# A change to a kernel

A Trainium2 kernel in Tile for eight cores. Each change is traced through the code before it is run; then its result is given, and at the end why.

## The inputs

From the reference program:

~~~python
kernel_name = 'mk_decoder_postln_d1_seqx_r8_bbb4d6'
~~~

The reference program's inputs, by name, type and shape, before any split over the cores:

~~~text
x: bfloat16 [16, 128, 128]
ctx_1024: bfloat16 [16, 128, 128]
L0_attn_ln_gamma: bfloat16 [128]
L0_attn_ln_beta: bfloat16 [128]
L0_attn_w_qkv: bfloat16 [128, 3072]
L0_attn_w_out: bfloat16 [1024, 128]
L0_attn_b_out: bfloat16 [128]
L0_ffn_gate_w: bfloat16 [128, 8]
L0_ffn_gate_b: bfloat16 [8]
L0_ffn_w1: bfloat16 [8, 128, 512]
L0_ffn_b1: bfloat16 [8, 512]
L0_ffn_w2: bfloat16 [8, 512, 128]
L0_ffn_b2: bfloat16 [8, 128]
L0_ffn_ln_g: bfloat16 [128]
L0_ffn_ln_b: bfloat16 [128]
~~~

## The kernel

This version passes the check below. Lines that stand in the diff are not repeated here, as marked.

~~~python
# ... lines 1 to 7 stand in the diff
FH = mybir.dt.float16
ALU = mybir.AluOpType
# ... lines 10 to 24 stand in the diff
    cos = np.tile(np.cos(ang).T, (4, 1))
    sin = np.tile(np.sin(ang).T, (4, 1))
    sel = np.zeros((128, 4, 128), np.float32)
    for j in range(4):
        for c in range(4):
# ... lines 30 to 342 stand in the diff
~~~

## The check

Each version is built for the chip and then run in the instruction-level simulator with its race detector on. The run must end, and the outputs must be finite and agree with the reference within bounds. A version can fail by a data race, a semaphore race, a deadlock, NaN or inf, wrong values, a read of memory that it has not written, or a refusal by the build. The simulator fills memory that was never written with NaN and refuses most reads of bytes that still belong to an earlier tile. Tile gives a tile its slot at its first write; tiles of one tag take their slots in the order in which the code first writes them, while other ready work may be reordered; a deadlock over slots is found when the kernel is built. The race detector takes semaphore waits and drains, with what follows from them, as order. Queue order serves between TensorE's matmuls and transposes, except in the row-tile case below; on another engine it does not order a compute instruction's write after an earlier compute instruction's read, whatever the distance. It also counts as data races, when nothing orders them, two engines on one PSUM bank and 32-partition quadrant, reads included; two matmuls from different row tiles of one tiling mode into one bank and quadrant; and two Pool instructions in which different Q7 cores both read or both write the same 16 partitions, the cores being counted from each operand's start partition. A wait on an engine's compute instruction covers its earlier compute instructions. Most reads of SBUF or PSUM bytes last written under another tensor's name are refused, padding included.

## Change 1, to the kernel above

~~~diff
--- before.py
+++ after.py
@@ -1,7 +1,7 @@
 import numpy as np
 import ml_dtypes
 from concourse import bass, mybir
-from concourse.libnrt import ArmIdentity, logical_to_physical_core_id
+from concourse.libnrt import ArmIdentity
 from concourse.kernels.custom_comms.operand import get_peer_info
 F32 = mybir.dt.float32
 BF = mybir.dt.bfloat16
@@ -10,15 +10,16 @@
 ACT = mybir.ActivationFunctionType
 AX = mybir.AxisListType
 PSUM = bass.MemoryType.PSUM
+ENG = mybir.EngineType
 H, HD, D, T, NB, E, F = 16, 64, 128, 128, 2, 8, 512
 EPS = 1e-5
 TEMP = 0.9
+SC2 = float(D**-0.5)
 def input_shard_spec():
     ax = ("core_a", "core_b", "hbm")
     return {"x": (ax, None, None), "ctx_1024": (ax, None, None)}
 def _constants():
     bf = ml_dtypes.bfloat16
-    ident = np.eye(128, dtype=np.float32)
     half = HD // 2
     inv = 1.0 / 10000.0 ** (np.arange(0, HD, 2, dtype=np.float32) / HD)
     ang = np.arange(T, dtype=np.float32)[:, None] * inv[None, :]
@@ -30,313 +31,446 @@
             sel[32 * j + c, c, :] = 1.0
     row0 = np.zeros((128, 128), np.float32)
     row0[0, :] = 1.0
-    pack = np.concatenate([ident, cos, sin, row0, sel.reshape(128, 512)], axis=1)
-    mask = np.triu(np.ones((T, T), np.float32), k=1) * np.float32(-1e10)
-    packf = np.concatenate([ident, mask], axis=1).astype(np.float32)
-    return pack.astype(bf), packf
+    cs = np.concatenate([cos, sin], axis=1).astype(np.float16)
+    sr = np.concatenate([row0, sel.reshape(128, 512)], axis=1).astype(bf)
+    mask = (np.triu(np.ones((T, T), np.float32), k=1) * np.float32(-1e10)).astype(np.float32)
+    return cs, sr, mask
 def kernel(tc, ins, outs):
     ins = {k: v[:] for k, v in ins.items()}
     nc = tc.nc
     out = outs[0][:]
-    x, ctx = ins["x"], ins["ctx_1024"]
     V, S, G, P, Q = nc.vector, nc.scalar, nc.gpsimd, nc.tensor, nc.sync
-    pack_np, packf_np = _constants()
-    pack_d = nc.inline_tensor(pack_np, name="cpack")
-    packf_d = nc.inline_tensor(packf_np, name="cpackf")
+    cs_np, sr_np, mask_np = _constants()
+    cs_d = nc.inline_tensor(cs_np, name="ccs")
+    sr_d = nc.inline_tensor(sr_np, name="csr")
+    mask_d = nc.inline_tensor(mask_np, name="cmask")
     with tc.sbuf_pool(name="sb", bufs=1) as sb, tc.tile_pool(
         name="ps", bufs=1, space=PSUM
-    ) as ps, tc.sbuf_pool(name="wk", bufs=2) as wk:
+    ) as ps, tc.sbuf_pool(name="wk", bufs=2) as wk, tc.manual_schedule():
+        def rt(shape, dt, name):
+            return ps.tile(shape, dt, name=name, tag="r", bufs=4)
+        def xt(shape, dt, name):
+            return ps.tile(shape, dt, name=name, tag="x", bufs=4)
         x_sb = sb.tile([128, NB, D], BF, name="x_sb")
-        Q.dma_start(out=x_sb[:], in_=x.rearrange("b t d -> t b d"))
+        Q.dma_start(out=x_sb[:], in_=ins["x"].rearrange("b t d -> t b d"))
         gcol = sb.tile([128, 2], BF, name="gcol")
         S.dma_start(out=gcol[:, 0:1], in_=ins["L0_attn_ln_gamma"].unsqueeze(1))
         S.dma_start(out=gcol[:, 1:2], in_=ins["L0_attn_ln_beta"].unsqueeze(1))
-        pack = sb.tile([128, 1024], BF, name="pack")
-        S.dma_start(out=pack[:], in_=pack_d[:])
-        wqkv = sb.tile([128, 3072], BF, name="wqkv")
+        wqkv = [sb.tile([128, 1024], BF, name=f"wqkv{i}") for i in range(3)]
         wq_d = ins["L0_attn_w_qkv"]
-        for i in range(3):
-            Q.dma_start(out=wqkv[:, 1024 * i : 1024 * (i + 1)], in_=wq_d[:, 1024 * i : 1024 * (i + 1)])
-        ident = pack[:, 0:128]
-        cos = pack[:, 128:256]
-        sin = pack[:, 256:384]
-        row0 = pack[:, 384:512]
-        sel = pack[:, 512:1024].rearrange("p (c k) -> p c k", c=4)
-        wout = sb.tile([128, 8, 128], BF, name="wout")
-        Q.dma_start(out=wout[:], in_=ins["L0_attn_w_out"].rearrange("(p c) d -> p c d", c=8))
-        packf = sb.tile([128, 256], F32, name="packf")
-        Q.dma_start(out=packf[:], in_=packf_d[:])
-        identf = packf[:, 0:128]
-        mask = packf[:, 128:256]
+        for i in range(2):
+            Q.dma_start(out=wqkv[i][:], in_=wq_d[:, 1024 * i : 1024 * (i + 1)])
+        csn = sb.tile([128, 256], FH, name="csn")
+        S.dma_start(out=csn[:], in_=cs_d[:])
+        cos, sin = csn[:, 0:128], csn[:, 128:256]
+        Q.dma_start(out=wqkv[2][:], in_=wq_d[:, 2048:3072])
+        sr = sb.tile([128, 640], BF, name="sr")
+        Q.dma_start(out=sr[:], in_=sr_d[:])
+        row0 = sr[:, 0:128]
+        sel = sr[:, 128:640].rearrange("p (c k) -> p c k", c=4)
         ctx_sb = sb.tile([128, NB, D], BF, name="ctx_sb")
-        Q.dma_start(out=ctx_sb[:], in_=ctx.rearrange("b t d -> t b d"))
-        bout = sb.tile([128, 128], BF, name="bout")
-        b2r = sb.tile([128, E * D], BF, name="b2r")
-        G.memset(bout[:], 0.0)
-        G.memset(b2r[:], 0.0)
-        Q.dma_start(out=bout[0:1, :], in_=ins["L0_attn_b_out"].unsqueeze(0))
-        Q.dma_start(out=b2r[0:1, :], in_=ins["L0_ffn_b2"].rearrange("e d -> (e d)").unsqueeze(0))
-        gw = sb.tile([128, E], BF, name="gw")
-        Q.dma_start(out=gw[:], in_=ins["L0_ffn_gate_w"])
-        bc = sb.tile([128, 264], BF, name="bc")
-        Q.dma_start(out=bc[:, 0:8], in_=ins["L0_ffn_gate_b"].partition_broadcast(128))
-        Q.dma_start(out=bc[:, 8:136], in_=ins["L0_ffn_ln_g"].partition_broadcast(128))
-        Q.dma_start(out=bc[:, 136:264], in_=ins["L0_ffn_ln_b"].partition_broadcast(128))
-        gb, lng, lnb = bc[:, 0:8], bc[:, 8:136], bc[:, 136:264]
+        Q.dma_start(out=ctx_sb[:], in_=ins["ctx_1024"].rearrange("b t d -> t b d"))
+        identf = sb.tile([128, 128], F32, name="identf")
+        G.memset(identf[:], 0.0)
+        G.affine_select(
+            out=identf[:], in_=identf[:], compare_op=ALU.not_equal, fill=1.0, base=0, pattern=[[-1, 128]], channel_multiplier=1
+        )
+        epst = sb.tile([128, 1], F32, name="epst")
+        V.memset(epst[:], EPS)
+        mhalf = sb.tile([128, 1], F32, name="mhalf")
+        V.memset(mhalf[:], -0.5)
+        identh = sb.tile([128, 128], FH, name="identh")
+        V.tensor_copy(identh[:], identf[:])
+        identb = sb.tile([128, 128], BF, name="identb")
+        V.tensor_copy(identb[:], identf[:])
+        S.preload_act_table_set("natural_log_exp_and_others")
+        rows = sb.tile([128, 128 + E * D], BF, name="rows")
+        G.memset(rows[:], 0.0)
+        bout, b2r = rows[:, 0:128], rows[:, 128 : 128 + E * D]
+        nm = [sb.tile([128, 4, 32], BF, name=f"nm{b}") for b in range(NB)]
+        vsb = [sb.tile([128, H, HD + 1], FH, name=f"vsb{b}") for b in range(NB)]
+        x2p = [sb.tile([128, D], FH, name=f"x2p{b}") for b in range(NB)]
+        for b in range(NB):
+            G.memset(nm[b][:], 0.0)
+            G.memset(vsb[b][:, :, HD : HD + 1], 1.0)
+            G.memset(x2p[b][:, 0:1], 1.0)
+        w1r = sb.tile([128, E, F], BF, name="w1r")
+        G.memset(w1r[0:1], 0.0)
+        wout = sb.tile([128, 4, 2, D], BF, name="wout")
+        wo = ins["L0_attn_w_out"].rearrange("(i u j p) d -> u p j i d", i=2, u=2, j=4)
         w1 = sb.tile([128, E, F], BF, name="w1")
         w2 = sb.tile([128, E, 4, D], BF, name="w2")
-        for i in range(2):
-            Q.dma_start(out=w1[:, 4 * i : 4 * i + 4, :], in_=ins["L0_ffn_w1"][4 * i : 4 * i + 4].rearrange("e d f -> d e f"))
-            Q.dma_start(
-                out=w2[:, 4 * i : 4 * i + 4],
-                in_=ins["L0_ffn_w2"][4 * i : 4 * i + 4].rearrange("e (p c) d -> p e c d", c=4),
-            )
-        b1c = sb.tile([128, E, 4], BF, name="b1c")
-        Q.dma_start(out=b1c[:], in_=ins["L0_ffn_b1"].rearrange("e (p c) -> p e c", c=4))
-        b1f = sb.tile([128, E, 4], F32, name="b1f")
-        G.tensor_copy(out=b1f[:], in_=b1c[:])
-        gwf = sb.tile([128, E], F32, name="gwf")
-        G.tensor_copy(out=gwf[:], in_=gw[:])
-        identh = sb.tile([128, 128], FH, name="identh")
-        G.tensor_copy(out=identh[:], in_=identf)
-        gath = sb.tile([128, 8, NB, D], BF, name="gath")
-        G.memset(gath[:], 0.0)
-        nm = sb.tile([128, NB, 4, 32], BF, name="nm")
-        G.memset(nm[:], 0.0)
-        vsb = sb.tile([128, NB, H, HD + 1], BF, name="vsb")
-        G.memset(vsb[:, :, :, HD : HD + 1], 1.0)
-        epst = sb.tile([128, 1], F32, name="epst")
-        V.memset(epst[:], EPS)
-        S.preload_act_table_set("natural_log_exp_and_others")
-        def rstd_of(mv, name):
-            l = wk.tile([128, 1], F32, name=name + "l", tag="rl")
-            r = wk.tile([128, 1], F32, name=name + "r", tag="rr")
-            S.activation(l[:], mv[:, 1:2], ACT.Ln, bias=epst[:, 0:1])
-            S.activation(r[:], l[:], ACT.Exp, scale=-0.5)
-            return r
+        gw = sb.tile([128, E], BF, name="gw")
+        bc = sb.tile([128, 264], BF, name="bc")
+        maskt = sb.tile([128, 128], F32, name="maskt")
+        def loads2():
+            for u in range(2):
+                for i in range(2):
+                    Q.dma_start(out=wout[64 * u : 64 * u + 64, :, i, :], in_=wo[u, :, :, i, :])
+            Q.dma_start(out=rows[0:1, 0:128], in_=ins["L0_attn_b_out"].unsqueeze(0))
+            Q.dma_start(out=maskt[:], in_=mask_d[:])
+            for i in range(2):
+                es = slice(4 * i, 4 * i + 4)
+                Q.dma_start(out=w1[1:128, es, :], in_=ins["L0_ffn_w1"][es, 1:128].rearrange("e d f -> d e f"))
+                Q.dma_start(out=w1r[1:128, es, :], in_=ins["L0_ffn_w1"][es, 0].unsqueeze(0).broadcast_to([127, 4, F]))
+                if i == 0:
+                    Q.dma_start(out=w1[0:1], in_=ins["L0_ffn_b1"].unsqueeze(0))
+            Q.dma_start(out=gw[:], in_=ins["L0_ffn_gate_w"])
+            Q.dma_start(out=bc[:, 0:8], in_=ins["L0_ffn_gate_b"].partition_broadcast(128))
+            Q.dma_start(out=rows[0:1, 128:], in_=ins["L0_ffn_b2"].rearrange("e d -> (e d)").unsqueeze(0))
+            for i in range(2):
+                es = slice(4 * i, 4 * i + 4)
+                Q.dma_start(out=w2[:, es], in_=ins["L0_ffn_w2"][es].rearrange("e (p c) d -> p e c d", c=4))
+            Q.dma_start(out=bc[:, 8:136], in_=ins["L0_ffn_ln_g"].partition_broadcast(128))
+            Q.dma_start(out=bc[:, 136:264], in_=ins["L0_ffn_ln_b"].partition_broadcast(128))
+        loads2()
+        gb, lng, lnb = bc[:, 0:8], bc[:, 8:136], bc[:, 136:264]
         def stats(src, name):
-            st = wk.tile([128, 6], F32, name=name + "st", tag="st")
-            mv = wk.tile([128, 2], F32, name=name + "mv", tag="mv")
+            st = wk.tile([128, 6], F32, name=name + "st", tag="st", bufs=4)
+            mv = wk.tile([128, 2], F32, name=name + "mv", tag="mv", bufs=4)
             V.bn_stats(st[:], src)
             V.bn_aggr(mv[:], st[:])
             return mv
-        xnT = sb.tile([128, NB, T], BF, name="xnT")
+        def rstd(mv, name, pool=False):
+            l = wk.tile([128, 1], F32, name=name + "l", tag="rl", bufs=4)
+            r = wk.tile([128, 1], F32, name=name + "r", tag="rr", bufs=4)
+            if pool:
+                V.tensor_scalar(l[:], mv[:, 1:2], EPS, None, ALU.add)
+                G.tensor_tensor(r[:], l[:], mhalf[:], ALU.pow)
+            else:
+                S.activation(l[:], mv[:, 1:2], ACT.Ln, bias=epst[:, 0:1])
+                S.activation(r[:], l[:], ACT.Exp, scale=-0.5)
+            return r
+        xnT = [sb.tile([128, T], FH, name=f"xnT{b}") for b in range(NB)]
+        wp = [sb.tile([128, 2, 16, 32], BF, name=f"wp{i}") for i in range(2)]
+        def wperm(i):
+            V.tensor_copy(wp[i][:], wqkv[i][:].rearrange("p (h t f) -> p t h f", t=2, f=32))
+        mvs = [stats(x_sb[:, b, :], f"a{b}") for b in range(NB)]
+        rss = [rstd(mvs[b], f"a{b}") for b in range(NB)]
         for b in range(NB):
-            mv = stats(x_sb[:, b, :], f"a{b}")
-            r = rstd_of(mv, f"a{b}")
-            xn = wk.tile([128, D], BF, name="xn")
-            V.tensor_scalar(xn[:], x_sb[:, b, :], mv[:, 0:1], r[:, 0:1], ALU.subtract, ALU.mult)
-            pt = ps.tile([128, T], BF, name="xt_ps", tag="small", bufs=2)
-            P.transpose(pt[:], xn[:], ident)
-            V.tensor_scalar(xnT[:, b, :], pt[:], gcol[:, 0:1], gcol[:, 1:2], ALU.mult, ALU.add)
-        ctxT = sb.tile([128, NB, T], BF, name="ctxT")
-        for b in range(NB):
-            pt = ps.tile([128, T], BF, name="ct_ps", tag="small", bufs=2)
-            P.transpose(pt[:], ctx_sb[:, b, :], ident)
-            S.copy(ctxT[:, b, :], pt[:])
-        rot = sb.tile([128, 2, 2, NB, 4, T], BF, name="rot")
-        for i in range(2):
-            raws = []
-            wp = sb.tile([128, 2, 16, 32], BF, name=f"wp{i}")
-            V.tensor_copy(
-                wp[:], wqkv[:, 1024 * i : 1024 * (i + 1)].rearrange("p (h t f) -> p t h f", t=2, f=32)
-            )
+            xn = wk.tile([128, D], FH, name="xn")
+            V.tensor_scalar(xn[:], x_sb[:, b, :], mvs[b][:, 0:1], rss[b][:, 0:1], ALU.subtract, ALU.mult)
+            pt_ = rt([128, T], FH, "xt_ps")
+            P.transpose(pt_[:], xn[:], identh[:])
+            V.tensor_scalar(xnT[b][:], pt_[:], gcol[:, 0:1], gcol[:, 1:2], ALU.mult, ALU.add)
+            wperm(b)
+        raw = {}
+        rot = {}
+        def qk(b, i):
             for t in range(2):
-                raw = sb.tile([128, NB, 4, T], BF, name=f"raw{i}{t}")
-                for cc in range(2):
-                    pq = ps.tile([128, 2, NB, T], F32, name="pq", tag="mid", bufs=2)
-                    for c2 in range(2):
-                        c = 2 * cc + c2
-                        P.matmul(
-                            pq[:, c2], lhsT=wp[:, t, 4 * c : 4 * c + 4, :].rearrange('p h f -> p (h f)'), rhs=xnT[:], start=True, stop=True
-                        )
-                    S.copy(raw[:, :, 2 * cc : 2 * cc + 2, :], pq[:].rearrange("p c b t -> p b c t"))
-                raws.append(raw)
-            for b in range(NB):
-                sh = [128, 4, T]
-                cb = cos.unsqueeze(1).broadcast_to(sh)
-                sb_ = sin.unsqueeze(1).broadcast_to(sh)
-                m = [wk.tile(sh, BF, name=f"rp{z}") for z in range(4)]
-                V.tensor_tensor(m[0][:], raws[0][:, b], cb, ALU.mult)
-                V.tensor_tensor(m[1][:], raws[1][:, b], sb_, ALU.mult)
-                V.tensor_tensor(rot[:, i, 0, b], m[0][:], m[1][:], ALU.subtract)
-                (G if i else V).tensor_tensor(m[2][:], raws[1][:, b], cb, ALU.mult)
-                V.tensor_tensor(m[3][:], raws[0][:, b], sb_, ALU.mult)
-                V.tensor_tensor(rot[:, i, 1, b], m[2][:], m[3][:], ALU.add)
-        for b in range(NB):
+                raw[b, i, t] = sb.tile([128, 4, T], FH, name=f"raw{b}{i}{t}")
+                pq = rt([128, 4, T], F32, "pq")
+                for c in range(4):
+                    P.matmul(
+                        pq[:, c], lhsT=wp[i][:, t, 4 * c : 4 * c + 4, :].rearrange("p h f -> p (h f)"), rhs=xnT[b][:],
+                        start=True, stop=True, skip_group_check=True,
+                    )
+                S.copy(raw[b, i, t][:], pq[:])
+        def rope(b, i, npool):
+            sh = [128, 4, T]
+            cb = cos.unsqueeze(1).broadcast_to(sh)
+            sb_ = sin.unsqueeze(1).broadcast_to(sh)
+            r = [sb.tile(sh, FH, name=f"rot{b}{i}{t}") for t in range(2)]
+            rot[b, i] = r
+            m = [wk.tile(sh, FH, name=f"rp{z}", bufs=4) for z in range(4)]
+            e = [V, V, V, V]
+            for z in range(npool):
+                e[3 - z] = G
+            r0, r1 = raw[b, i, 0][:], raw[b, i, 1][:]
+            e[3].tensor_tensor(m[3][:], r0, sb_, ALU.mult)
+            e[0].tensor_tensor(m[0][:], r0, cb, ALU.mult)
+            e[1].tensor_tensor(m[1][:], r1, sb_, ALU.mult)
+            V.tensor_tensor(r[0][:], m[0][:], m[1][:], ALU.subtract)
+            e[2].tensor_tensor(m[2][:], r1, cb, ALU.mult)
+            V.tensor_tensor(r[1][:], m[2][:], m[3][:], ALU.add)
+        def vproj(b):
             for i in range(2):
-                pv = ps.tile([128, 8, HD], F32, name="pv", tag="mid", bufs=2)
-                P.matmul(pv[:], lhsT=xnT[:, b, :], rhs=wqkv[:, 2048 + 512 * i : 2560 + 512 * i], start=True, stop=True)
-                S.copy(vsb[:, b, 8 * i : 8 * i + 8, 0:HD], pv[:])
-        x1 = sb.tile([128, NB, D], F32, name="x1")
-        x2 = sb.tile([128, NB, D], F32, name="x2")
-        x2h = sb.tile([128, NB, T], FH, name="x2h")
-        x2l = sb.tile([128, NB, T], F32, name="x2l")
-        gate = sb.tile([128, NB, E], F32, name="gate")
-        for b in range(NB):
-            sp = ps.tile([128, 4, 4, T], F32, name="sp", tag="big")
+                pv = rt([128, 8, HD], F32, "pv")
+                P.matmul(pv[:], lhsT=xnT[b][:], rhs=wqkv[2][:, 512 * i : 512 * i + 512], start=True, stop=True)
+                S.copy(vsb[b][:, 8 * i : 8 * i + 8, 0:HD], pv[:])
+        ctxT = [sb.tile([128, T], FH, name=f"ctxT{b}") for b in range(NB)]
+        def ctxprep(b):
+            mv = stats(ctx_sb[:, b, :], f"cx{b}")
+            cc_ = wk.tile([128, D], FH, name="cc_")
+            V.tensor_scalar(cc_[:], ctx_sb[:, b, :], mv[:, 0:1], None, ALU.subtract)
+            p_ = rt([128, T], FH, "ct_ps")
+            P.transpose(p_[:], cc_[:], identh[:])
+            S.copy(ctxT[b][:], p_[:])
+        spj = {}
+        def scores(b):
+            for j in range(4):
+                spj[b, j] = xt([128, 4, T], F32, f"sp{j}")
             for c in range(4):
                 for t in range(2):
                     for j in range(4):
                         r = slice(32 * j, 32 * j + 32)
                         P.matmul(
-                            sp[:, j, c, :], lhsT=rot[r, 0, t, b, c, :], rhs=rot[r, 1, t, b, c, :],
+                            spj[b, j][:, c, :], lhsT=rot[b, 0][t][r, c, :], rhs=rot[b, 1][t][r, c, :],
                             start=(t == 0), stop=(t == 1), skip_group_check=True,
                         )
-            V.tensor_reduce(nm[:, b, :, 0:4], sp[:], AX.X, ALU.max, negate=True)
-            nt_ps = ps.tile([128, T], BF, name="nt_ps", tag="small", bufs=2)
-            P.transpose(nt_ps[:], nm[:, b].rearrange("p j c -> p (j c)"), ident)
-            nmT = wk.tile([128, T], BF, name="nmT")
-            V.tensor_copy(nmT[:], nt_ps[:])
-            stp = ps.tile([128, 4, 4, T], F32, name="stp", tag="big")
+        def rowmax(b, j):
+            V.tensor_reduce(nm[b][:, j, 0:4], spj[b, j][:], AX.X, ALU.max, negate=True)
+        nmT = [sb.tile([128, T], BF, name=f"nmT{b}") for b in range(NB)]
+        def nmt(b):
+            p_ = rt([128, T], BF, "nt_ps")
+            P.transpose(p_[:], nm[b][:].rearrange("p j c -> p (j c)"), identb[:])
+            S.copy(nmT[b][:], p_[:])
+        pt = {}
+        def scoresT(b):
+            st = [xt([128, 4, T], F32, f"st{j}") for j in range(4)]
             for c in range(4):
                 for t in range(3):
                     for j in range(4):
                         r = slice(32 * j, 32 * j + 32)
                         if t < 2:
-                            lh, rh = rot[r, 1, t, b, c, :], rot[r, 0, t, b, c, :]
+                            lh, rh = rot[b, 1][t][r, c, :], rot[b, 0][t][r, c, :]
                         else:
-                            lh, rh = sel[r, c, :], nmT[r, :]
-                        P.matmul(stp[:, j, c, :], lhsT=lh, rhs=rh, start=(t == 0), stop=(t == 2), skip_group_check=True)
-            pt = wk.tile([128, 4, 4, T], BF, name="pt")
+                            lh, rh = sel[r, c, :], nmT[b][r, :]
+                        P.matmul(st[j][:, c, :], lhsT=lh, rhs=rh, start=(t == 0), stop=(t == 2), skip_group_check=True)
             for j in range(4):
-                S.activation(pt[:, j], stp[:, j], ACT.Exp, scale=HD**-0.5)
-            osb = wk.tile([128, 8, 128], BF, name="osb")
-            op = ps.tile([128, 4, 512], F32, name="op", tag="big")
-            ov = op[:, :, 0 : 4 * (HD + 1)].rearrange("p g (h d) -> p g h d", d=HD + 1)
-            for h in range(H):
-                P.matmul(ov[:, h // 4, h % 4, :], lhsT=pt[:, h % 4, h // 4, :], rhs=vsb[:, b, h, :], start=True, stop=True)
-            rs = wk.tile([128, 4, 4], F32, name="rs")
-            V.reciprocal(rs[:], ov[:, :, :, HD])
-            for g in range(4):
-                V.tensor_tensor(
-                    osb[:, :, 32 * g : 32 * g + 32].rearrange("p c (h e) -> p h e c", e=8),
-                    ov[:, g, :, 0:HD].rearrange("p h (e c) -> p h e c", c=8),
-                    rs[:, g, :].unsqueeze(2).unsqueeze(3).broadcast_to([128, 4, 8, 8]),
-                    ALU.mult,
-                )
-            ot_ps = ps.tile([128, 8, T], BF, name="ot_ps", tag="small", bufs=2)
-            for c in range(8):
-                P.transpose(ot_ps[:, c, :], osb[:, c, :], ident)
-            ot = wk.tile([128, 8, T], BF, name="ot")
-            S.copy(ot[:], ot_ps[:])
-            ap = ps.tile([128, D], F32, name="ap", tag="small", bufs=2)
-            P.matmul(ap[:], lhsT=row0, rhs=bout[:], start=True, stop=False)
-            P.matmul(ap[:], lhsT=ident, rhs=x_sb[:, b, :], start=False, stop=False)
-            for c in range(8):
-                P.matmul(ap[:], lhsT=ot[:, c, :], rhs=wout[:, c, :], start=False, stop=(c == 7))
+                pt[b, j] = sb.tile([128, 4, T], FH, name=f"pt{b}{j}")
+                S.activation(pt[b, j][:], st[j][:], ACT.Exp, scale=HD**-0.5)
+        osb = {}
+        def av(b, j):
+            op = rt([128, 4, HD + 1], F32, "op")
+            for c in range(4):
+                P.matmul(op[:, c, :], lhsT=pt[b, j][:, c, :], rhs=vsb[b][:, 4 * c + j, :], start=True, stop=True, skip_group_check=True)
+            rs = wk.tile([128, 4], F32, name="rs")
+            V.reciprocal(rs[:], op[:, :, HD])
+            osb[b, j] = sb.tile([128, 4, HD], FH, name=f"osb{b}{j}")
+            V.tensor_tensor(osb[b, j][:], op[:, :, 0:HD], rs[:].unsqueeze(2).broadcast_to([128, 4, HD]), ALU.mult)
+        ot = {}
+        def otr(b, j):
+            p_ = rt([128, 2, T], FH, "ot_ps")
+            for i in range(2):
+                P.transpose(p_[:, i, :], osb[b, j][:, 2 * i : 2 * i + 2, :].rearrange("p h d -> p (h d)"), identh[:])
+            ot[b, j] = sb.tile([128, 2, T], FH, name=f"ot{b}{j}")
+            S.copy(ot[b, j][:], p_[:])
+        x1 = [sb.tile([128, D], F32, name=f"x1{b}") for b in range(NB)]
+        x2 = [sb.tile([128, D], F32, name=f"x2{b}") for b in range(NB)]
+        x2T = [sb.tile([128, T], FH, name=f"x2T{b}") for b in range(NB)]
+        x2b = [sb.tile([128, D], F32, name=f"x2b{b}") for b in range(NB)]
+        gate = [sb.tile([128, E], F32, name=f"gate{b}") for b in range(NB)]
+        gwf = sb.tile([128, E], F32, name="gwf")
+        def proj_a(b):
+            at = rt([128, D], F32, "at_ps")
+            P.matmul(at[:], lhsT=bout, rhs=row0, start=True, stop=False)
+            P.matmul(at[:], lhsT=x_sb[:, b, :], rhs=identb[:], start=False, stop=False)
+            ap = rt([128, D], F32, "ap")
+            P.matmul(ap[:], lhsT=row0, rhs=bout, start=True, stop=False)
+            P.matmul(ap[:], lhsT=identb[:], rhs=x_sb[:, b, :], start=False, stop=False)
+            return at, ap
+        def xattn(b, at, ap, pool, tanh):
+            for j in range(4):
+                for i in range(2):
+                    last = j == 3 and i == 1
+                    P.matmul(at[:], lhsT=wout[:, j, i, :], rhs=ot[b, j][:, i, :], start=False, stop=last)
+                    P.matmul(ap[:], lhsT=ot[b, j][:, i, :], rhs=wout[:, j, i, :], start=False, stop=last)
+            qT = wk.tile([128, T], FH, name="qT")
+            S.copy(qT[:], at[:])
             mv = stats(ap[:], f"b{b}")
-            r = rstd_of(mv, f"b{b}")
-            V.tensor_scalar(x1[:, b, :], ap[:], mv[:, 0:1], r[:, 0:1], ALU.subtract, ALU.mult)
-            qt_ps = ps.tile([128, T], F32, name="qt_ps", tag="small", bufs=2)
-            P.transpose(qt_ps[:], x1[:, b, :], identf)
-            qT = wk.tile([128, T], FH, name="qT")
-            V.tensor_copy(qT[:], qt_ps[:])
-            s2 = ps.tile([128, T], F32, name="s2", tag="small", bufs=2)
-            P.matmul(s2[:], lhsT=qT[:], rhs=ctxT[:, b, :], start=True, stop=True)
+            r = rstd(mv, f"b{b}", pool)
+            s2 = rt([128, T], F32, "s2")
+            P.matmul(s2[:], lhsT=qT[:], rhs=ctxT[b][:], start=True, stop=True)
+            yield
             ns = wk.tile([128, T], F32, name="ns")
-            nmx = wk.tile([128, 1], F32, name="nmx")
-            c = float(D**-0.5)
-            V.tensor_tensor(ns[:], s2[:], mask, ALU.add)
-            V.tensor_reduce(nmx[:], ns[:], AX.X, ALU.max, negate=True)
-            V.tensor_scalar(ns[:], ns[:], nmx[:, 0:1], None, ALU.add)
+            mx = wk.tile([128, 1], F32, name="mx")
+            V.tensor_tensor_reduce(ns[:], s2[:], maskt[:], SC2, -3.0e38, ALU.add, ALU.max, mx[:])
+            nb = wk.tile([128, 1], F32, name="nb")
+            V.tensor_scalar(nb[:], mx[:], r[:, 0:1], -1.0, ALU.mult, ALU.mult)
             pb = wk.tile([128, T], FH, name="pb")
             rsum = wk.tile([128, 1], F32, name="rsum")
-            S.activation(pb[:], ns[:], ACT.Exp, scale=c, accum_out=rsum[:])
+            S.activation(pb[:], ns[:], ACT.Exp, scale=r[:, 0:1], bias=nb[:, 0:1], accum_out=rsum[:])
+            V.tensor_scalar(x1[b][:], ap[:], mv[:, 0:1], r[:, 0:1], ALU.subtract, ALU.mult)
+            pT_ps = rt([128, T], FH, "pT_ps")
+            P.transpose(pT_ps[:], pb[:], identh[:])
+            yield
             rr = wk.tile([128, 1], F32, name="rr2")
             V.reciprocal(rr[:], rsum[:])
-            pT_ps = ps.tile([128, T], FH, name="pT_ps", tag="small", bufs=2)
-            P.transpose(pT_ps[:], pb[:], identh[:])
             pT = wk.tile([128, T], FH, name="pT")
             V.tensor_copy(pT[:], pT_ps[:])
-            o2 = ps.tile([128, D], F32, name="o2", tag="small", bufs=2)
+            o2 = rt([128, D], F32, "o2")
             P.matmul(o2[:], lhsT=pT[:], rhs=ctx_sb[:, b, :], start=True, stop=True)
+            yield
             y = wk.tile([128, D], F32, name="y")
-            V.scalar_tensor_tensor(y[:], o2[:], rr[:, 0:1], x1[:, b, :], ALU.mult, ALU.add)
+            V.scalar_tensor_tensor(y[:], o2[:], rr[:, 0:1], x1[b][:], ALU.mult, ALU.add)
             mv = stats(y[:], f"c{b}")
-            r = rstd_of(mv, f"c{b}")
-            V.tensor_scalar(x2[:, b, :], y[:], mv[:, 0:1], r[:, 0:1], ALU.subtract, ALU.mult)
-            xt = ps.tile([128, T], F32, name="x2t_ps", tag="small", bufs=2)
-            P.transpose(xt[:], x2[:, b, :], identf)
-            S.copy(x2h[:, b, :], xt[:])
-            V.tensor_copy(x2l[:, b, :], xt[:])
-        for b in range(NB):
-            lg = ps.tile([128, E], F32, name="lg", tag="small", bufs=2)
-            P.matmul(lg[:], lhsT=x2l[:, b, :], rhs=gwf[:], start=True, stop=True)
+            r = rstd(mv, f"c{b}", pool)
+            yield
+            V.tensor_scalar(x2p[b][:, 1:D], y[:, 1:D], mv[:, 0:1], r[:, 0:1], ALU.subtract, ALU.mult)
+            xp = rt([128, T], FH, "xp")
+            P.transpose(xp[:], x2p[b][:], identh[:])
+            V.tensor_scalar(x2[b][:], y[:], mv[:, 0:1], r[:, 0:1], ALU.subtract, ALU.mult)
+            V.tensor_copy(x2T[b][:], xp[:])
+            xf = rt([128, T], F32, "xf")
+            P.transpose(xf[:], x2[b][:], identf[:])
+            G.tensor_tensor(x2b[b][:], x2[b][:], lnb, ALU.add)
+            yield
+            xfs = wk.tile([128, T], F32, name="xfs")
+            V.tensor_copy(xfs[:], xf[:])
+            lg = rt([128, E], F32, "lg")
+            P.matmul(lg[:], lhsT=xfs[:], rhs=gwf[:], start=True, stop=True)
+            yield
             l = wk.tile([128, E], F32, name="l")
             V.tensor_tensor(l[:], lg[:], gb, ALU.add)
             m8 = wk.tile([128, 8], F32, name="m8")
             V.max(m8[:], l[:])
-            nb = wk.tile([128, 1], F32, name="nb")
+            nb = wk.tile([128, 1], F32, name="gnb")
             V.tensor_scalar(nb[:], m8[:, 0:1], m8[:, 1:2], -0.5 / TEMP, ALU.add, ALU.mult)
             th = wk.tile([128, E], F32, name="th")
             S.activation(th[:], l[:], ACT.Tanh, scale=1.0 / TEMP, bias=nb[:, 0:1])
+            yield
             V.tensor_scalar(th[:], th[:], 0.5, 0.5, ALU.mult, ALU.add)
-            V.scalar_tensor_tensor(gate[:, b, :], l[:], m8[:, 1:2], th[:], ALU.is_ge, ALU.mult)
-        acc = [None, None]
-        yall = ps.tile([128, 2, NB, 4, D], F32, name="yall", tag="big")
-        for g in range(2):
-            ye = [yall[:, g, b] for b in range(NB)]
-            for b in range(NB):
-                P.matmul(ye[b], lhsT=row0, rhs=b2r[:, 512 * g : 512 * g + 512], start=True, stop=False, skip_group_check=True)
-            for e4 in range(4):
-                e = 4 * g + e4
-                hT = wk.tile([128, 4, NB, T], BF, name="hT")
-                for cc in range(2):
-                    hp = ps.tile([128, 2, NB, T], F32, name="hp", tag="mid", bufs=2)
-                    for c2 in range(2):
-                        c = 2 * cc + c2
-                        P.matmul(
-                            hp[:, c2], lhsT=w1[:, e, :].rearrange("p (f c) -> p c f", c=4)[:, c, :], rhs=x2h[:],
-                            start=True, stop=True,
-                        )
-                        S.activation(hT[:, c], hp[:, c2], ACT.Gelu, bias=b1f[:, e, c : c + 1])
-                for b in range(NB):
-                    for c in range(4):
-                        P.matmul(
-                            ye[b][:, e4, :], lhsT=hT[:, c, b, :], rhs=w2[:, e, c, :], start=False, stop=(c == 3),
-                            skip_group_check=True,
-                        )
-            for b in range(NB):
-                for e4 in range(4):
-                    e = 4 * g + e4
-                    a = wk.tile([128, D], F32, name=f"acc{b}")
-                    if acc[b] is None:
-                        V.tensor_scalar(a[:], ye[b][:, e4, :], gate[:, b, e : e + 1], None, ALU.mult)
-                    else:
-                        V.scalar_tensor_tensor(a[:], ye[b][:, e4, :], gate[:, b, e : e + 1], acc[b][:], ALU.mult, ALU.add)
-                    acc[b] = a
-        S.preload_act_table_set("natural_log_exp_and_others")
-        res = sb.tile([128, NB, D], BF, name="res")
-        for b in range(NB):
-            x2b = wk.tile([128, D], F32, name="x2b")
-            G.tensor_tensor(x2b[:], x2[:, b, :], lnb, ALU.add)
+            V.scalar_tensor_tensor(gate[b][:], l[:], m8[:, 1:2], th[:], ALU.is_ge, ALU.mult)
+            yield
+        w1p = sb.tile([128, E, F], FH, name="w1p")
+        def w1prep(e):
+            G.tensor_tensor(w1p[:, e], w1[:, e], w1r[:, e], ALU.subtract)
+        yg = {}
+        acc = {}
+        def ffn_h(b, e):
+            hp = xt([128, 4, T], F32, "hp")
+            for c in range(4):
+                P.matmul(
+                    hp[:, c], lhsT=w1p[:, e].rearrange("p (f c) -> p c f", c=4)[:, c, :], rhs=x2T[b][:],
+                    start=True, stop=True, skip_group_check=True,
+                )
+            hT = wk.tile([128, 4, T], FH, name="hT", bufs=4)
+            S.activation(hT[:], hp[:], ACT.Gelu)
+            return hT
+        def ffn_y(b, e, hT):
+            g, e4 = divmod(e, 4)
+            if e4 == 0:
+                yg[b, g] = rt([128, 4, D], F32, "yg")
+                P.matmul(yg[b, g][:], lhsT=row0, rhs=b2r[:, 512 * g : 512 * g + 512], start=True, stop=False, skip_group_check=True)
+            yy = yg[b, g][:, e4, :]
+            for c in range(4):
+                P.matmul(yy, lhsT=hT[:, c, :], rhs=w2[:, e, c, :], start=False, stop=(c == 3), skip_group_check=True)
+        def comb(b, e):
+            g, e4 = divmod(e, 4)
+            yy = yg[b, g][:, e4, :]
+            a = wk.tile([128, D], F32, name=f"acc{b}")
+            if e == 0:
+                V.tensor_scalar(a[:], yy, gate[b][:, 0:1], None, ALU.mult)
+            else:
+                V.scalar_tensor_tensor(a[:], yy, gate[b][:, e : e + 1], acc[b][:], ALU.mult, ALU.add)
+            acc[b] = a
+        res = [sb.tile([128, D], BF, name=f"res{b}") for b in range(NB)]
+        def tail(b, pool):
             mv = stats(acc[b][:], f"d{b}")
-            r = rstd_of(mv, f"d{b}")
+            r = rstd(mv, f"d{b}", pool)
             t1 = wk.tile([128, D], F32, name="t1")
             V.scalar_tensor_tensor(t1[:], acc[b][:], mv[:, 0:1], lng, ALU.subtract, ALU.mult)
+            yield
             t2 = wk.tile([128, D], F32, name="t2")
-            V.scalar_tensor_tensor(t2[:], t1[:], r[:, 0:1], x2b[:], ALU.mult, ALU.add)
+            V.scalar_tensor_tensor(t2[:], t1[:], r[:, 0:1], x2b[b][:], ALU.mult, ALU.add)
             mv = stats(t2[:], f"e{b}")
-            r = rstd_of(mv, f"e{b}")
-            V.tensor_scalar(res[:, b, :], t2[:], mv[:, 0:1], r[:, 0:1], ALU.subtract, ALU.mult)
-        with tc.collective(replica_groups=[list(range(8))], shared_outs=[gath[:]], sems=1) as cc:
-            (recv,) = cc.sems
-            for arm in tc.SwitchCoreId([mybir.EngineType.Pool]):
-                rank = arm.logical % 8
-                chip = int(arm) - int(arm) % 8
-                rank_of = {ArmIdentity(chip + k, n=512).logical % 8: ArmIdentity(chip + k, n=512) for k in range(8)}
-                root = rank_of[0]
-                if rank:
-                    info = get_peer_info(arm.pa, root.pa)
-                    cc.remote_dma(
-                        gath[:, rank], res[:], remote_sem=recv, pid=root.pa.pnc, routing_id=root.pa.rid,
-                        dma_engine_mask=info.peer_dma_mask,
-                    )
-                else:
-                    cc.wait_entry_barrier(synchronizes=[gath[:]])
-                    tot = sum(bin(get_peer_info(rank_of[k].pa, root.pa).peer_dma_mask).count("1") for k in range(1, 8))
-                    cc.wait_inc(recv, tot, acquire=[gath[:]])
+            r = rstd(mv, f"e{b}", pool)
+            yield
+            V.tensor_scalar(res[b][:], t2[:], mv[:, 0:1], r[:, 0:1], ALU.subtract, ALU.mult)
+            yield
         ov = out.rearrange("(r b) t d -> t r b d", b=NB)
-        Q.dma_start(out=ov[:, 0], in_=res[:])
-        G.dma_start(out=ov[:, 1:8], in_=gath[:, 1:8])
+        gath = [sb.tile([128, 8, D], BF, name=f"gath{b}") for b in range(NB)]
+        def send(b):
+            with tc.collective(replica_groups=[list(range(8))], shared_outs=[gath[b][:]], sems=1) as cc:
+                (recv,) = cc.sems
+                for arm in tc.SwitchCoreId([ENG.Pool]):
+                    rank = arm.logical % 8
+                    chip = int(arm) - int(arm) % 8
+                    rank_of = {ArmIdentity(chip + k, n=512).logical % 8: ArmIdentity(chip + k, n=512) for k in range(8)}
+                    root = rank_of[0]
+                    if rank:
+                        info = get_peer_info(arm.pa, root.pa)
+                        cc.remote_dma(
+                            gath[b][:, rank], res[b][:], remote_sem=recv, pid=root.pa.pnc, routing_id=root.pa.rid,
+                            dma_engine_mask=info.peer_dma_mask,
+                        )
+                    else:
+                        cc.wait_entry_barrier(synchronizes=[gath[b][:]])
+                        tot = sum(bin(get_peer_info(rank_of[k].pa, root.pa).peer_dma_mask).count("1") for k in range(1, 8))
+                        cc.wait_inc(recv, tot, acquire=[gath[b][:]])
+            Q.dma_start(out=ov[:, 0, b], in_=res[b][:])
+            G.dma_start(out=ov[:, 1:8, b], in_=gath[b][:, 1:8])
+        qk(0, 0)
+        qk(0, 1)
+        rope(0, 0, 0)
+        rope(0, 1, 1)
+        qk(1, 0)
+        qk(1, 1)
+        rope(1, 0, 1)
+        scores(0)
+        vproj(0)
+        G.tensor_copy(out=gwf[:], in_=gw[:])
+        for j in range(4):
+            rowmax(0, j)
+        nmt(0)
+        scoresT(0)
+        rope(1, 1, 1)
+        vproj(1)
+        ctxprep(0)
+        for j in range(4):
+            av(0, j)
+        scores(1)
+        for e in range(8):
+            w1prep(e)
+        a0 = proj_a(0)
+        for j in range(4):
+            otr(0, j)
+        g0 = xattn(0, *a0, False, False)
+        rowmax(1, 0)
+        rowmax(1, 1)
+        next(g0)
+        rowmax(1, 2)
+        rowmax(1, 3)
+        nmt(1)
+        next(g0)
+        scoresT(1)
+        ctxprep(1)
+        next(g0)
+        next(g0)
+        next(g0)
+        for j in range(4):
+            av(1, j)
+        a1 = proj_a(1)
+        for j in range(4):
+            otr(1, j)
+        g1 = xattn(1, *a1, False, False)
+        next(g1)
+        next(g0)
+        next(g1)
+        next(g1)
+        next(g1)
+        next(g1)
+        for _ in range(2):
+            next(g0)
+        def ffn(b, gen=None):
+            hs = [ffn_h(b, 0), ffn_h(b, 1)]
+            for e in range(8):
+                if e + 2 < 8:
+                    hs.append(ffn_h(b, e + 2))
+                ffn_y(b, e, hs[e])
+                if gen is not None and e < 3:
+                    next(gen)
+                if e >= 2:
+                    comb(b, e - 2)
+            comb(b, 6)
+            comb(b, 7)
+        ffn(0, g1)
+        t0 = tail(0, True)
+        hs = [ffn_h(1, 0), ffn_h(1, 1)]
+        for e in range(8):
+            if e + 2 < 8:
+                hs.append(ffn_h(1, e + 2))
+            ffn_y(1, e, hs[e])
+            if e < 3:
+                next(t0)
+            if e == 3:
+                send(0)
+            if e >= 2:
+                comb(1, e - 2)
+        S.preload_act_table_set("natural_log_exp_and_others")
+        comb(1, 6)
+        comb(1, 7)
+        for _ in tail(1, False):
+            pass
+        send(1)
~~~

### Trace

1. Hunks in order.
 - Imports and constants: `ENG` and `SC2` appear, the packed constants split into `cs`, `sr` and `mask`, and identities are now built on chip.
 - Pools: `tc.manual_schedule()`; PSUM has tag "r" with 4 slots and tag "x" with 4, 8 banks.
 - Loads: `wqkv` becomes three tiles, `wout` is regrouped, `rows` merges `bout` and `b2r`, `w1r` is new.
 - Body: tiles split per batch and per row group; cross attention becomes a generator; centred `w1p` replaces the bias.
 - Tail: two collectives, `gath[b]` of [128, 8, 128] each; `G.memset(gath[:], 0.0)` is removed.

2. On-chip identity: `G.memset(identf[:], 0.0)`, then `affine_select` with `channel_multiplier=1` and step -1. Partition p, column j gives p-j; zero takes fill 1. Each Q7 core reads only partitions it wrote. `identh` and `identb` are V copies issued before the first transpose. Closed.

3. Do the heads still line up? `wp[i][:, t, 4c:4c+4]` puts head 4c+j at partitions 32j..32j+31. `av` pairs `pt[b, j][:, c, :]` with `vsb[b][:, 4 * c + j, :]`. In `otr`, columns 2i and 2i+1 land on partition 64u+p for head 8i+4u+j. The `wout` view "(i u j p) d" has p=64 and the same row number, (8i+4u+j)·64+p. They agree.

4. PSUM groups. `scores` gives each row group j its own tile, so row tiles never share a bank. Within a bank, c=0 runs t=0 and t=1 before c=1 starts, so the start flag clears bits of finished columns only. `scoresT` runs t=0,1,2 per c likewise. In `yg` only the `row0` matmul starts, over all 512 columns, and later ones add. `comb` reads the bank on V between TensorE writes; Tile orders same-bank accesses within a tensor. No lost partial sum.

5. Can the "r" slots deadlock? After five `next(g0)`, `xf` of batch 0 is live, its reader `V.tensor_copy(xfs[:], xf[:])` being in the sixth. The four `av(1, j)` then cycle through the other three slots. Next `at` and `ap` take two and `otr` uses the last, each freed by its `S.copy`. With `at` copied out, `s2` fits before the sixth step releases `xf`. Slots come from a free pool at first write, so one held slot does not stop the rest. In tag "x", the four `sp` tiles are freed by the four `rowmax` calls before `scoresT`, and the `st` tiles by the Exp calls. No cycle found.

6. Generator counts. `xattn` yields after `s2`, `pT_ps`, `o2`, `rstd`, `xf`, `lg`, Tanh and gate: 8. `g0` gets 1+1+3+1+2 = 8. `g1` gets 1+4, then 3 in `ffn(0, g1)` for e=0,1,2: 8, before the first use of `gate[1]`. `t0` gets 3 trips at e=0,1,2; the third writes `res[0]`, and `send(0)` is at e=3. Every value exists in time.

7. Algebra of cross attention. `qT` copies unnormalised `at`. The dropped mean term is the mean times the sum of the key row; `ctxprep` subtracts the key mean, making that sum zero. The Exp scale `r` and bias -mx·r restore the normalised softmax, with `SC2` applied before. The mask becomes about -8.8e8, still finite. The query result is equivalent.

8. Algebra of the FFN. `x2` is normalised without gamma, so its entries sum to zero and entry 0 equals minus the others. `w1p` rows 1..127 are w1[d]-w1[0]; row 0 is b1-0, from `w1[0:1]` and the memset `w1r[0:1]`. `x2p[:, 0:1]` is 1. The product is the projection plus bias. Chunk c takes f=4p+c, as `w2` does with "(p c)". Hence no bias operand is missed.

9. Operands. Each transpose output matches its input type. `tensor_tensor_reduce` takes one PSUM input, `s2`. GpSimd gets only SBUF operands, among them the rope inputs, `w1`, `w1r`, `x2`, and the pow on `l` and `mhalf`; whether pow is legal there the Trainium skill does not say, and no printed line refutes it. Two-input V operations start at partition 0, so no different-quadrant pair arises.

10. Who writes `gath[b]` now? The only writer is `cc.remote_dma(gath[b][:, rank], res[b][:], ... pid=root.pa.pnc ...)`. Ranks 1 to 7 send to the root, so on the root slices 1..7 are filled and `wait_inc(recv, tot, ...)` covers them. Slice 0 is unread there.

11. On ranks 1 to 7 the `if rank:` arm only sends; no arm writes the local `gath[b]`. Yet `G.dma_start(out=ov[:, 1:8, b], in_=gath[b][:, 1:8])` stands outside the switch and runs on every core. Before the change, `G.memset(gath[:], 0.0)` gave these bytes zeros everywhere. Now rank 3, say, reads 7·128 BF elements on each of 128 partitions that nothing on that core or any peer wrote. Does `shared_outs=[gath[b][:]]` close it? It declares the outputs and supplies no bytes in the printed lines. The sb pool has `bufs=1` with distinct names, so no initialised tile lies beneath. The read reaches NaN fill on seven cores and moves it into their `out`.

12. Remaining: the two sends. The root's Pool waits inside `send(0)`, while peers' `res[0]` depend only on their own work; the pow instructions of `tail(0, True)` precede it on Pool. `tail(1, False)` needs no Pool. Nothing waits in a circle.

13. Weighing: slots, banks, layouts and algebra close. The removed memset leaves a certain read of unwritten SBUF on every non-root core, on every schedule, first at the output DMA of `send(0)`. The root's own result looks right, so a pass is conceivable if a plain DMA copy on the other ranks goes unchecked. The expected failure is a read of never-written memory, with NaN in those outputs as its other face.

Verdict before the run: it reads memory that it has not written, or goes out of bounds (chance of passing: 42 in 100).

### Result

The version read memory that it had not written, or went out of bounds.

~~~text
concourse.bass_interp.WorkerFailure: Worker process crashed during simulation: 3 (exit code 1), 4 (exit code 1), 5 (exit code 1), 6 (exit code 1), 7 (exit code 1), 8 (exit code 1)
Worker 3 raised RuntimeError: Attempt to read data for sbuf tensor gath0_226 (id: 65) accessed memory that's uninitialized
(The other workers' errors are in this exception's `raised`, and on stderr.)
~~~

## Trying a fix

Step 11 found this. The message's gath0_226 is `gath[0]`, read by the output DMA in `send(0)`; worker 3 is quoted, and 4 to 8 also exited. Restoring the removed memset for both `gath[b]` supplies the bytes, covering the same slip in `send(1)`.

~~~diff
--- before.py
+++ after.py
@@ -372,4 +372,6 @@
         ov = out.rearrange("(r b) t d -> t r b d", b=NB)
         gath = [sb.tile([128, 8, D], BF, name=f"gath{b}") for b in range(NB)]
+        for b in range(NB):
+            G.memset(gath[b][:], 0.0)
         def send(b):
             with tc.collective(replica_groups=[list(range(8))], shared_outs=[gath[b][:]], sems=1) as cc:
~~~

Each core now writes both `gath` tiles before `send`, so every core's output DMA reads zeros or received data. The memsets precede the collectives in code, and `shared_outs=[gath[b][:]]` names the same tiles, so the peers' writes should follow them. No space or semaphore is added. The remaining risk is a second fault hidden by the crash, such as a race around the two sends or values beyond the bounds. Chance of passing: 77 in 100.

The patched version failed with a semaphore race.

~~~text
concourse.bass_interp.WorkerRaceCondition: Worker process crashed during simulation: 1 (exit code 1), 2 (exit code 1), 3 (exit code 1), 4 (exit code 1), 5 (exit code 1), 6 (exit code 1), 7 (exit code 1), 8 (exit code 1)
Worker 1 raised bass_rust.SemaphoreRace: Pool (I-1056) waits for semaphore $255 monotonic_255 >= 16, which can be met by core 0 (I-1049) (incremented it to 2), core 3 (I-1049) (incremented it to 4), core 2 (I-1049) (incremented it to 6), core 4 (I-1049) (incremented it to 8), core 7 (I-1049) (incremented it to 10), core 6 (I-1049) (incremented it to 12), core 5 (I-1049) (incremented it to 14), core 1 (I-1049) (incremented it to 16) and also by core 5 (I-1049) (incremented it to 14), core 1 (I-1049) (incremented it to 16), core 3 (I-1698) (incremented it to 18), core 7 (I-1698) (incremented it  [cut]
[cut]
~~~

### A second try, on top of the first

The unwritten read no longer shows; the crash hid a semaphore race. Worker 1's Pool wait I-1056 wants $255 >= 16. Eight cores' I-1049 add 2 each, giving 16, but I-1698 of cores 3 and 7 can also count; the text is cut there. The pair is likely the ready signals of `send(0)` and `send(1)`, sharing one counter. Change 1 made two collectives. Since no peer receives anything back from the root, nothing orders a sender's later signal after another core's first wait, or after every increment which that wait counts. A repair can supply that order or remove the second signal. No printed call supplies it, so one collective after both tails carries both batches, as one DMA, keeping `tot` right.

~~~diff
--- before.py
+++ after.py
@@ -356,5 +356,5 @@
                 V.scalar_tensor_tensor(a[:], yy, gate[b][:, e : e + 1], acc[b][:], ALU.mult, ALU.add)
             acc[b] = a
-        res = [sb.tile([128, D], BF, name=f"res{b}") for b in range(NB)]
+        res = sb.tile([128, NB, D], BF, name="res")
         def tail(b, pool):
             mv = stats(acc[b][:], f"d{b}")
@@ -368,12 +368,11 @@
             r = rstd(mv, f"e{b}", pool)
             yield
-            V.tensor_scalar(res[b][:], t2[:], mv[:, 0:1], r[:, 0:1], ALU.subtract, ALU.mult)
+            V.tensor_scalar(res[:, b, :], t2[:], mv[:, 0:1], r[:, 0:1], ALU.subtract, ALU.mult)
             yield
         ov = out.rearrange("(r b) t d -> t r b d", b=NB)
-        gath = [sb.tile([128, 8, D], BF, name=f"gath{b}") for b in range(NB)]
-        for b in range(NB):
-            G.memset(gath[b][:], 0.0)
-        def send(b):
-            with tc.collective(replica_groups=[list(range(8))], shared_outs=[gath[b][:]], sems=1) as cc:
+        gath = sb.tile([128, 8, NB, D], BF, name="gath")
+        G.memset(gath[:], 0.0)
+        def send():
+            with tc.collective(replica_groups=[list(range(8))], shared_outs=[gath[:]], sems=1) as cc:
                 (recv,) = cc.sems
                 for arm in tc.SwitchCoreId([ENG.Pool]):
@@ -385,13 +384,13 @@
                         info = get_peer_info(arm.pa, root.pa)
                         cc.remote_dma(
-                            gath[b][:, rank], res[b][:], remote_sem=recv, pid=root.pa.pnc, routing_id=root.pa.rid,
+                            gath[:, rank], res[:], remote_sem=recv, pid=root.pa.pnc, routing_id=root.pa.rid,
                             dma_engine_mask=info.peer_dma_mask,
                         )
                     else:
-                        cc.wait_entry_barrier(synchronizes=[gath[b][:]])
+                        cc.wait_entry_barrier(synchronizes=[gath[:]])
                         tot = sum(bin(get_peer_info(rank_of[k].pa, root.pa).peer_dma_mask).count("1") for k in range(1, 8))
-                        cc.wait_inc(recv, tot, acquire=[gath[b][:]])
-            Q.dma_start(out=ov[:, 0, b], in_=res[b][:])
-            G.dma_start(out=ov[:, 1:8, b], in_=gath[b][:, 1:8])
+                        cc.wait_inc(recv, tot, acquire=[gath[:]])
+            Q.dma_start(out=ov[:, 0], in_=res[:])
+            G.dma_start(out=ov[:, 1:8], in_=gath[:, 1:8])
         qk(0, 0)
         qk(0, 1)
@@ -467,6 +466,4 @@
             if e < 3:
                 next(t0)
-            if e == 3:
-                send(0)
             if e >= 2:
                 comb(1, e - 2)
@@ -476,3 +473,3 @@
         for _ in tail(1, False):
             pass
-        send(1)
+        send()
~~~

One collective leaves only eight ready signals of 2 each, so no later signal can meet the wait for 16. Its tile shapes, single send per peer, `tot` and output DMAs are those of the passing kernel, and `gath` is zeroed on every core. The tiles take the same total bytes. The batch 0 result now waits for batch 1 before it is sent. Numerical bounds and races in the rewritten compute part remain the risk. Chance of passing: 85 in 100.

The patched version passed the check.

The run confirms the patch as a whole, not run on a chip; the first try ran the zeroing alone, and the merge was never run without the zeroing. Both faults are cured, with more order than needed: batch 0's send waits for batch 1's tail, so the change's early send and two collectives are given up. "no peer receives anything back from the root" holds for data only: core 0 issues a ready signal as well.

## Why change 1 failed

The first rule is that most reads of an SBUF tile, a DMA's included, need bytes that the same core wrote into that tile or received there. A join after the arms can make a reader wait for a count, but a count supplies no bytes. In the first kernel `G.memset(gath[:], 0.0)` protected the copy outside the switch on every sender; the change deleted it.

The second rule is that an increment which a wait did not count must be ordered after that wait, or after the increments that it counted. A later collective's ready signals on the same counter have to obey it. The first kernel was safe because it had one collective, so no later round of ready signals existed. Zeroing the buffers only let the simulation get far enough to show this.

On a chip (not run) the senders of the failing version would copy stale SBUF into `ov[:, 1:8, b]` of their own `out`. The patched version writes zeros there, as the first kernel did.

The trace in hindsight. The forecast of the failure was right, and steps 10 and 11 decided it. One clause of step 11 is false: "moves it into their `out`". The simulator refused the read, so nothing was moved. The 7·128 elements per partition recount to 896. Seven senders follow from the code; the first message names six workers.

Step 12 looked at the two sends for a circle of waits, but did not ask whether the second collective's ready signals could be counted by a wait of the first. The second run reported a race on one counter, and the pass with a single collective ties it to these signals. The pow on GpSimd, left open in step 9, is kept by the patched version, which passed the build and the simulator.

To carry over. When a change removes a memset of a gather buffer that only one rank receives into, check every read placed after the core switch: each core that runs it must have written those bytes itself or received them. When it also splits one collective into two, check what orders the second round of ready signals after the first round's waits, or after the increments which those waits count.
